# A change to a kernel

A Trainium2 kernel in raw Bass. Each change is traced through the code before it is run; then its result is given, and at the end why.

## The inputs

From the reference program:

~~~python
kernel_name = 'mk_cond_resid_d2_seqx_r2_b4e9fa'
~~~

The reference program's inputs, by name, type and shape:

~~~text
x: float32 [8, 512, 512]
cond_256: float32 [8, 128]
mask_SxS_bk1: bool [512, 512]
L0_cond_Wq: float32 [512, 512]
L0_cond_Wk: float32 [512, 512]
L0_cond_Wv: float32 [512, 512]
L0_cond_Wo: float32 [512, 512]
L0_cond_rms_scale: float32 [512]
L0_cond_Wc: float32 [1024, 128]
L0_cond_bc: float32 [1024]
L1_cond_q_right: float32 [4, 128]
L1_cond_spectral_gate: float32 [1, 1, 1, 128]
~~~

## The kernel

This version passes the check below. Parts that the changes do not touch are left out, as marked.

~~~python
from contextlib import ExitStack
import concourse.bass as bass
from concourse import mybir
ALU = mybir.AluOpType
ACT = mybir.ActivationFunctionType
AX_X = mybir.AxisListType.X
F32 = mybir.dt.float32
F32R = mybir.dt.float32r
BF16 = mybir.dt.bfloat16
U8 = mybir.dt.uint8
P = 128
B, S, E = 8, 512, 512
H, D = 16, 32
C = 128
KC = E // P
TC = S // P
HG = P // D
NG = H // HG
U = B * NG
TILES = TC * HG
N = U * TILES
RING, SLOTS = 12, HG + 1
EARLY = ((4, range(0, 3)), (5, range(3, 6)), (6, range(6, 9)))
EARLY_END = 9
SCORE_AHEAD, MASK_AHEAD, EXP_AHEAD = 7, 5, 2
SCORE_BANKS, TURN_BANKS = 3, 3
ALL, HALVES = tuple(range(TC)), ((0, 1), (2, 3))
GROUPS = [(u, ALL) for u in range(U - 2)] + [(u, half) for half in HALVES for u in (U - 2, U - 1)]
V = len(GROUPS)
ORDER = [(v, u, i, c) for v, (u, chunks) in enumerate(GROUPS) for i in range(HG) for c in chunks]
SIZE = [HG * len(chunks) for _, chunks in GROUPS]
FIRST = [sum(SIZE[:v]) for v in range(V + 1)]
KIND = ["early"] * NG + ["whole"] * (U - 2 - NG) + ["half"] * 4
GROUP_OF = {(u, c): v for v, (u, chunks) in enumerate(GROUPS) for c in chunks}
VALUES_AT = {"early": 1, "whole": 1, "half": 1}
INVERT_AT = {'early': 2, 'whole': 0, 'half': 0}
SPREAD_AT = {"half": 1}
SCALE_OUT_AT = {'early': 2, 'whole': 1, 'half': 2}
NORM_AT = {'early': 6, 'whole': 3, 'half': 4}
HI_AT = {"half": 6}
LO_AT = {'half': 6}
MASKS = {'early': (1, 1, 1, 1, 0, 4, 0, 0, 2, 2, 0, 0, 2, 0, 2, 0), 'whole': (2, 1, 1, 0, 0, 3, 1, 1, 1, 0, 2, 1, 1, 1, 1, 0), 'half': (0, 1, 2, 2, 1, 1, 1, 0)}
EXPS = {'early': (0, 4, 2, 1, 1, 2, 0, 0, 0, 1, 1, 1, 0, 1, 1, 1), 'whole': (0, 5, 2, 0, 0, 0, 2, 0, 2, 1, 0, 0, 3, 1, 0, 0), 'half': (0, 2, 1, 1, 1, 2, 0, 1)}
BY_ACT = {'early': '0111011110011001', 'whole': '0101010101010101', 'half': '01010011'}
BY_ACT = "".join(BY_ACT[kind] for kind in KIND)
CHUNKS, LATE = TC * B - 3, (TC * B - 3, TC * B - 2, TC * B - 1)
POOL_GROUPS, LATE_X = V - 5, TC * (B - 1)
PROJECT_AT = {m: [(m + NG, at) for at in (3, 4, 4, 6, 6, 8, 9, 10, 10, 12, 13, 14)] for m in range(CHUNKS - 3)}
PROJECT_AT[CHUNKS - 3] = [(V - 4, at) for at in (3, 3, 4, 4, 4, 4, 5, 5, 5, 6, 6, 7)]
# ... lines 50 to 52 left out
LATE_SHIFTS = {V - 4: (V - 4 - NG,), V - 3: (V - 3 - NG, LATE_X), V - 2: (LATE_X + 1, LATE_X + 2), V - 1: (LATE_X + 3,)}
SQUARE = {(m + NG + 1, 0): m for m in range(CHUNKS - 1)} | {(V - 1, 2): CHUNKS - 1}
RESCALE = {(m + NG + 1, 1): m for m in range(CHUNKS - 1)} | {(V - 1, 2): CHUNKS - 1}
RESIDUAL = {(m + NG + 1, 1 if m < CHUNKS - 3 else 3): m for m in range(CHUNKS - 1)} | {(V - 1, 6): CHUNKS - 1}
WARM = 10
MASKED = 1e30
QSCALE = -float(D) ** -0.5
RMS_EPS, NORM_EPS = 1e-6, 1e-8
def f32(ap):
    return ap.bitcast(F32)
class Rows:
    def __init__(self, nc, ctx, scr):
        self.q = ctx.enter_context(nc.sbuf_tensor("q_rows", [P, 2, HG, S], F32R))
        self.k = ctx.enter_context(nc.sbuf_tensor("k_rows", [P, 2, HG, S], F32R))
        self.q_in = [ctx.enter_context(nc.semaphore(f"q_in{i}")) for i in range(2)]
        self.k_in = [ctx.enter_context(nc.semaphore(f"k_in{i}")) for i in range(2)]
        self.last_k_in = ctx.enter_context(nc.semaphore("last_k_in"))
        self.scr = scr
    def load_q(self, sp, u, r):
        sp.dma_start(f32(self.q[r * D:(r + 1) * D, u % 2]),
                     self.scr["q"][u, r % 2].rearrange("(i d) t -> d i t", d=D)).then_inc(self.q_in[u % 2], 16)
    def load_k(self, sp, u, r):
        sp.dma_start(f32(self.k_of(u)[r * D:(r + 1) * D]),
                     self.scr["k"][u, r // 2].rearrange("(i d) t -> d i t", d=D)).then_inc(
                         self.last_k_in if u == U - 1 else self.k_in[u % 2], 16)
    def k_of(self, u):
        return self.last_k if u == U - 1 else self.k[:, u % 2]
class Scores:
    def __init__(self, nc, ctx, rows, mask_bias, probs, score_ps):
        self.rows, self.mask_bias, self.probs, self.ps = rows, mask_bias, probs, score_ps
        self.den = ctx.enter_context(nc.sbuf_tensor("den", [P, 2, HG, TC], F32))
        self.least = ctx.enter_context(nc.sbuf_tensor("least", [P, 32], F32))
        self.scored, self.masked, self.exped, self.turned, self.inverted, self.spread, self.passed = [
            ctx.enter_context(nc.semaphore(n))
            for n in ("scored", "masked", "exped", "turned", "inverted", "spread", "passed")]
    def score(self, pe, n):
        v, u, i, c = ORDER[n]
        if n == FIRST[v]:
            pe.wait_ge(self.rows.q_in[u % 2], 64 * (u // 2 + 1))
            if u == U - 1:
                pe.wait_ge(self.rows.last_k_in, 64)
            else:
                pe.wait_ge(self.rows.k_in[u % 2], 64 * (u // 2 + 1))
        if n >= SCORE_BANKS:
            pe.wait_ge(self.masked, n - SCORE_BANKS + 1)
        pe.matmul(self.ps[:, n % SCORE_BANKS, :], self.rows.q[:, u % 2, i, c * P:(c + 1) * P], self.rows.k_of(u)[:, i, :],
                  start=True, stop=True).then_inc(self.scored, 1)
    def mask(self, dve, n):
        v, u, i, c = ORDER[n]
        dve.wait_ge(self.scored, n + 1)
        if n >= RING:
            dve.wait_ge(self.turned, n - RING + 1)
        dve.sem_inc(self.passed, 1)
        dve.tensor_tensor_reduce(self.probs[:, n % RING, :], self.ps[:, n % SCORE_BANKS, :], self.mask_bias[:, c, :], 1.0,
                                 3e38, ALU.add, ALU.min, self.least[:, n % 32:n % 32 + 1]).then_inc(self.masked, 1)
    def exp(self, act, n):
        v, u, i, c = ORDER[n]
        act.wait_ge(self.masked, n + 1)
        if n == FIRST[v] and v >= 2:
            act.wait_ge(self.inverted, v - 1)
        act.activation(self.probs[:, n % RING, :], self.probs[:, n % RING, :], ACT.Exp,
                       bias=self.least[:, n % 32:n % 32 + 1], scale=-1.0,
                       accum_out=self.den[:, v % 2, i, c:c + 1]).then_inc(self.exped, 1)
def projections(nc, held, block, banks, xT, wT, scr, raw, setup, rows, scores, late, done, wo_hi, wo_lo, mask, condT,
                cond, wcT, bc, rms_scale, q_right, gate, mod_scr, mask_bias, rot, ident):
    with ExitStack() as ctx:
        def sb(name, shape, dt):
            return ctx.enter_context(nc.sbuf_tensor(name, shape, dt))
        def sem(name):
            return held.enter_context(nc.semaphore(name))
        x_raw = [raw[:, 0], raw[:, 1]]
        w_raw = [raw[:, 2], raw[:, 3]]
        w_hi = [sb(f"w_hi_{n}", [P, KC, E], F32R) for n in "qkv"] + [wo_hi]
        w_lo = [sb(f"w_lo_{n}", [P, KC, E], F32R) for n in "qkv"] + [wo_lo]
        x_hi = sb("x_hi", [P, 2, KC, S], F32R)
        x_lo = sb("x_lo", [P, 2, KC, S], F32R)
        qk_hi = [late[:, j, :].bitcast(F32R) for j in range(4)]
        qk_lo = [late[:, 4 + j, :].bitcast(F32R) for j in range(4)]
        v_out = sb("v_out", [P, 4, E], F32)
# ... lines 132 to 150 left out
        mod = sb("mod", [B, 2 * E], F32)
        neg_half = sb("neg_half", [P, 1], F32)
        left = w_raw[0].rearrange("p k (i d) -> p k i d", i=4)
        right = w_raw[1].rearrange("p k (j d) -> p k j d", j=4)
# ... lines 155 to 169 left out
        x_hi_ready, x_lo_ready = sem("x_hi_ready"), sem("x_lo_ready")
        v_copied = sem("v_copied")
        qk_hi_ready = sem("qk_hi_ready")
        projected, qk_lo_ready, v_stored, qk_stored, mod_stored = done
        VT, QKT = TC, 2 * NG
        TASKS = VT + QKT
        W_ORDER = (2, 0, 1, 3)
        LOADED = 16 * 8
        @block.sync
        def _(sp):
            def load_x(b, p):
                sp.dma_start(x_raw[p], xT[b].rearrange("(k p) t -> p k t", p=P)).then_inc(x_in[p], 16)
            def load_w(n):
                sp.dma_start(w_raw[n % 2], wT[W_ORDER[n]].rearrange("(k p) e -> p k e", p=P)).then_inc(w_in[n % 2], 16)
# ... lines 184 to 194 left out
            sp.dma_start(quat[:, 8:12, :], q_right.partition_broadcast(P)).then_inc(loaded, 16)
            sp.dma_start(gate_b[:, :], gate.partition_broadcast(P)).then_inc(loaded, 16)
            sp.dma_start(wc[:, :], wcT).then_inc(loaded, 16)
            sp.dma_start(bc8[:, :], bc.partition_broadcast(B)).then_inc(loaded, 16)
            sp.dma_start(rms8[:, :], rms_scale.partition_broadcast(B)).then_inc(loaded, 16)
            load_x(1, 1)
            sp.wait_ge(second_lo, KC)
            load_w(3)
            def store_v(b, c):
                sp.wait_ge(v_copied, VT * b + c + 1)
                sp.dma_start(scr["v"][b, c], v_out[:, c, :]).then_inc(v_stored[c], 16)
            def store_qk(b, which, g):
                sp.wait_ge(qk_lo_ready, QKT * b + NG * which + g + 1)
                to = scr["qk"[which]][b * NG + g]
                sp.dma_start(to[0], late[:, g, :]).then_inc(qk_stored[g], 16)
                sp.dma_start(to[1], late[:, 4 + g, :]).then_inc(qk_stored[g], 16)
            def batch(b, p, more, unit=None):
                for c in range(TC):
                    store_v(b, c)
                    if unit == 1:
                        rows.load_q(sp, 1, c)
                        rows.load_k(sp, 1, c)
                if more:
                    if not (isinstance(b, int) and b == 0):
                        sp.wait_ge(x_lo_ready, b)
                    load_x(b + 2, p)
                for which in range(2):
                    if unit == 0 and which == 1:
                        sp.wait_ge(mod_ready, 1)
                        sp.dma_start(mod_scr, mod[:, :]).then_inc(mod_stored, 16)
                        sp.wait_ge(rot_ready, 1)
                        sp.wait_ge(x_lo_ready, B - 1)
                        for g in range(2):
                            sp.wait_ge(qk_stored[g], 64)
                    for g in range(NG):
                        store_qk(b, which, g)
                        if unit == 0 and which == 1:
                            rows.load_q(sp, 0, g)
                            rows.load_k(sp, 0, g)
# ... lines 234 to 241 left out
        def _(act):
            def split_w(n):
                act.wait_ge(w_in[n % 2], 16)
                act.activation(w_hi[W_ORDER[n]][:, :, :], w_raw[n % 2], ACT.Copy).then_inc(w_hi_ready, 1)
            def split_x(b, p):
                act.wait_ge(x_in[p], 8 * (b + p))
                if not (isinstance(b, int) and b < 2):
                    act.wait_ge(projected, TASKS * (b - 1))
                act.activation(x_hi[:, p], x_raw[p], ACT.Copy).then_inc(x_hi_ready, 1)
            def batch(b, p, more, first=False, last=False):
                for c in range(VT):
                    act.wait_ge(projected, TASKS * b + c + 1)
                    if not first:
                        act.wait_ge(v_stored[c], 16 * b)
                    act.activation(v_out[:, c, :], proj[:, c, :], ACT.Copy).then_inc(v_copied, 1)
                if first:
                    split_w(2)
                for m in range(QKT):
                    act.wait_ge(projected, TASKS * b + VT + m + 1)
                    if not (first and m < 4):
                        act.wait_ge(qk_stored[m % 4], 64 * b + 32 * (m // 4))
                    act.activation(qk_hi[m % 4], proj[:, m % 4, :], ACT.Copy,
                                   scale=QSCALE if m < NG else 1.0).then_inc(qk_hi_ready, 1)
                    if first and m == NG - 1:
                        act.wait_ge(loaded, LOADED)
                        act.activation(c_sig[:, :], cT[:, :], ACT.Exp, scale=-1.0).then_inc(sig_exp, 1)
                    if m == (NG if first else 1) and more:
                        split_x(b + 1, 1 - p)
                    for after, tiles in EARLY:
                        for n in tiles if last and m == after + 1 else ():
                            scores.exp(act, n)
            act.dma_start(x_raw[0][:, 0], xT[0, 0:P, :]).then_inc(first_x_in[0], 16)
            for k in range(KC):
                act.wait_ge(first_w_in[k], 16)
                act.activation(w_hi[2][:, k], w_raw[0][:, k], ACT.Copy).then_inc(first_hi, 1)
                act.wait_ge(first_x_in[k], 16)
                act.activation(x_hi[:, 0, k], x_raw[0][:, k], ACT.Copy).then_inc(first_hi, 1)
# ... lines 279 to 288 left out
            def split_w(n):
                dve.wait_ge(w_hi_ready, n - 1)
                dve.tensor_tensor(w_lo[W_ORDER[n]][:, :, :], w_raw[n % 2], f32(w_hi[W_ORDER[n]][:, :, :]),
                                  ALU.subtract).then_inc(w_lo_ready, 1)
            def split_x(b, p):
                dve.wait_ge(x_hi_ready, b)
                dve.tensor_tensor(x_lo[:, p], x_raw[p], f32(x_hi[:, p]), ALU.subtract).then_inc(x_lo_ready, 1)
            done = [0]
            def link(ins):
                done[0] += 1
                ins.then_inc(dve_step, 1)
                dve.wait_ge(dve_step, done[0])
# ... lines 301 to 313 left out
            def batch(b, p, more, first=False, last=False):
                for m in range(QKT):
                    dve.wait_ge(qk_hi_ready, QKT * b + m + 1)
                    dve.scalar_tensor_tensor(qk_lo[m % 4], proj[:, m % 4, :], QSCALE if m < NG else 1.0,
                                             late[:, m % 4, :], ALU.mult, ALU.subtract).then_inc(qk_lo_ready, 1)
                    if first and m == NG - 1:
                        mask_and_gate()
                    if m == (NG if first else 1) and more:
                        split_x(b + 1, 1 - p)
                    if last and m == 0:
                        dve.wait_ge(rot_ready, 1)
                    for after, tiles in EARLY:
                        for n in tiles if last and m == after else ():
                            scores.mask(dve, n)
# ... lines 328 to 351 left out
        def _(pe):
            def warm():
                pe.wait_ge(warm_set, 1)
                for _ in range(WARM):
                    last = pe.matmul(banks[:, 7, :], mask_bias[:, 0, 0:P], mask_bias[:, 0, :], start=True, stop=True)
                last.then_inc(warmed, 1)
            def first_values():
                for k in range(KC):
                    for way, hi_count, lo_count in ((0, 2, 0), (1, 2, 1), (2, 2, 2)) if k < KC - 1 else ():
                        pe.wait_ge(first_hi, 2 * k + hi_count)
                        if lo_count:
                            pe.wait_ge(first_lo, 2 * k + lo_count)
                        for c in range(VT):
                            x_part, w_part = x_lo if way == 2 else x_hi, w_lo if way == 1 else w_hi
                            pe.matmul(proj[:, c, :], x_part[:, 0, k, c * P:(c + 1) * P], w_part[2][:, k, :],
                                      start=(k == 0 and way == 0), stop=False)
                pe.wait_ge(first_lo, 2 * KC)
                for c in range(VT):
                    t = slice(c * P, (c + 1) * P)
                    pe.matmul(proj[:, c, :], x_hi[:, 0, KC - 1, t], w_hi[2][:, KC - 1, :], start=False, stop=False)
                    pe.matmul(proj[:, c, :], x_hi[:, 0, KC - 1, t], w_lo[2][:, KC - 1, :], start=False, stop=False)
                    pe.matmul(proj[:, c, :], x_lo[:, 0, KC - 1, t], w_hi[2][:, KC - 1, :], start=False,
                              stop=True).then_inc(projected, 1)
            def passes(out, hi, lo, other_hi, other_lo, second=False):
                for k in range(KC):
                    if second:
                        pe.wait_ge(second_lo, k + 1)
                    pe.matmul(out, hi(k), other_hi(k), start=(k == 0), stop=False)
                    pe.matmul(out, hi(k), other_lo(k), start=False, stop=False)
                    last = pe.matmul(out, lo(k), other_hi(k), start=False, stop=(k == KC - 1))
                last.then_inc(projected, 1)
            def batch(b, p, first=False, last=False):
                if first:
                    first_values()
                for c in range(VT) if not first else ():
                    if c == 0:
                        pe.wait_ge(x_lo_ready, b)
                    pe.wait_ge(qk_lo_ready, QKT * b - 4 + c + 1)
                    t = slice(c * P, (c + 1) * P)
                    passes(proj[:, c, :], lambda k: x_hi[:, p, k, t], lambda k: x_lo[:, p, k, t],
                           lambda k: w_hi[2][:, k, :], lambda k: w_lo[2][:, k, :])
                for m in range(QKT):
                    if m < 4:
                        pe.wait_ge(v_copied, VT * b + m + 1)
                    else:
                        pe.wait_ge(qk_lo_ready, QKT * b + m - 3)
                    w = m // NG
                    if first and m == NG:
                        pe.wait_ge(w_lo_ready, 1)
                    e = slice((m % NG) * P, (m % NG + 1) * P)
                    passes(proj[:, m % 4, :], lambda k: w_hi[w][:, k, e], lambda k: w_lo[w][:, k, e],
                           lambda k: x_hi[:, p, k, :], lambda k: x_lo[:, p, k, :], second=first and m == 0)
                    for after, tiles in EARLY:
                        for n in tiles if last and m == after else ():
                            if n == 0:
                                pe.wait_ge(mod_ready, 1)
                            scores.score(pe, n)
# ... lines 409 to 421 left out
        def _(pool):
            done = [0]
            def link(ins):
                done[0] += 1
                ins.then_inc(pool_step, 1)
                pool.wait_ge(pool_step, done[0])
# ... lines 428 to 472 left out
            for i in range(4):
                last = pool.tensor_scalar(rot[:, i, i, :], rot[:, i, i, :], 1.0, 1.0, ALU.mult, ALU.add)
            last.then_inc(rot_ready, 1)
def attention(nc, held, block, banks, x, scr, rows, scores, late, late_x, done, mod_scr, out, rot, ident, wo_hi, wo_lo):
    with ExitStack() as ctx:
        def sb(name, shape, dt=F32):
            return ctx.enter_context(nc.sbuf_tensor(name, shape, dt))
        def sem(name):
            return held.enter_context(nc.semaphore(name))
        probs, den = scores.probs, scores.den
        scored, masked, exped, turned = scores.scored, scores.masked, scores.exped, scores.turned
        inverted, spread, passed = scores.inverted, scores.spread, scores.passed
        projected, qk_lo_ready, v_stored, qk_stored, mod_stored = done
        values_and_k = sb("v_sb", [P, 2, TC, E], F32R)
        v_sb = f32(values_and_k[:, :, :, :])
        turned_probs = sb("turned_probs", [P, SLOTS, TC, S])
        inv = sb("inv", [P, HG, TC])
        inv_d = sb("inv_d", [P, TC, HG, D])
        inv_T = sb("inv_T", [P, S])
        o_T = sb("o_T", [P, S])
        o_hi = sb("o_hi", [P, 2, NG, S], F32R)
        o_lo = sb("o_lo", [P, 2, NG, S], F32R)
        mod = sb("mod_b", [P, 2, 2 * E])
        x_s = late[:, 4:6, :]
        scaled = sb("scaled", [P, E])
        junk = sb("junk", [P, E], BF16)
# ... lines 499 to 505 left out
        acc = late[:, 6:8, :]
        turn_ps, value_ps, y_ps = [banks[:, j, :] for j in (0, 1, 4)], banks[:, 2, :], banks[:, 3, :]
        late_ps = banks[:, 5:8, :]
        v_in = [sem(f"v_in{i}") for i in range(2)]
        mod_in = [sem(f"mod_in{i}") for i in range(2)]
        x_in = [sem(f"xc_in{i}") for i in range(2)]
        stored = [sem(f"stored{i}") for i in range(2)]
# ... lines 513 to 526 left out
        PLACES = []
# ... lines 528 to 532 left out
        PLACE = {what: at for at, what in enumerate(PLACES)}
        def by_act(n):
            return BY_ACT[n] == "1"
        def outs(eng, n):
            return BY_ACT[:n + 1].count("1" if eng == "act" else "0")
        def turn_bank(what, n):
            return turn_ps[PLACE[what, n] % TURN_BANKS]
        def bank_free(pe, what, n):
            at = PLACE[what, n] - TURN_BANKS
            kind, n = PLACES[at] if at >= 0 else (None, 0)
            if kind == "scale":
                pe.wait_ge(scale_out, n + 1)
            elif kind == "tile" and by_act(n):
                pe.wait_ge(out_act, outs("act", n))
            elif kind == "tile":
                pe.wait_ge(out_dve, outs("dve", n))
        def span(chunks):
            return slice(chunks[0] * P, (chunks[-1] + 1) * P)
        def take_waits(eng):
            eng.sem_inc(passed, 1)
        def rotation_products(eng, to, chunk):
            return eng.tensor_tensor(to.rearrange("p j (i d) -> p j i d", i=4), rot[:, :, :, :],
                                     chunk.rearrange("p (j d) -> p j d", j=4).unsqueeze(2).to_broadcast([P, 4, 4, C]),
                                     ALU.mult)
        rows.last_k = values_and_k[:, 0]
# ... lines 558 to 564 left out
        def x_of(m):
            return late_x[:, m % TC] if m >= LATE_X else x_s[:, m % 2]
        def y_of(m):
            return y_ps if m < CHUNKS else late_ps[:, m - CHUNKS, :]
        @block.sync
        def _(sp):
            def load_unit(u):
                if u >= 2:
                    sp.wait_ge(scored, TILES * (u - 1))
                for r in range(4):
                    rows.load_q(sp, u, r)
                    if u < U - 1:
                        rows.load_k(sp, u, r)
            def load_v(b):
                if b >= 2:
                    sp.wait_ge(valued, NG * (b - 1))
                sp.dma_start(v_sb[:, b % 2], scr["v"][b].rearrange("c p e -> p c e")).then_inc(v_in[b % 2], 16)
            def load_mod(b):
                if b >= 2:
                    sp.wait_ge(summed, TC * (b - 1))
                sp.dma_start(mod[:, b % 2], mod_scr[b].partition_broadcast(P)).then_inc(mod_in[b % 2], 16)
            def load_x(b, c):
                if TC * b + c >= 2:
                    sp.wait_ge(rotated, TC * b + c - 1)
                sp.dma_start(x_s[:, c % 2], x[b, c * P:(c + 1) * P, :]).then_inc(x_in[c % 2], 16)
            def store(m):
                b, c = m // TC, m % TC
                sp.wait_ge(rotated, m + 1)
                sp.dma_start(out[b, c * P:(c + 1) * P, :], acc[:, c % 2]).then_inc(stored[c % 2], 16)
            for j in range(4):
                sp.wait_ge(v_stored[j], 16 * B)
            load_v(0)
            for j in range(4):
                sp.wait_ge(qk_stored[j], 16 * 4 * B)
            sp.wait_ge(mod_stored, 16)
            for v, (u, chunks) in enumerate(GROUPS):
                b, g = u // NG, u % NG
                if NG <= v < NG + LATE_X:
                    load_x(v // NG - 1, v % NG)
                if v >= NG + 2:
                    store(v - NG - 2)
# ... lines 606 to 608 left out
                    sp.wait_ge(valued, NG * (B - 1))
                    for r in range(4):
                        rows.load_k(sp, U - 1, r)
                if g == 0:
                    load_mod(b)
                if g == 1 and b + 1 < B:
                    load_v(b + 1)
                if v == V - 5:
                    for c in range(TC):
                        sp.dma_start(late_x[:, c], x[B - 1, c * P:(c + 1) * P, :]).then_inc(late_in[c], 16)
            store(CHUNKS - 1)
            for j, m in enumerate(LATE):
# ... lines 621 to 627 left out
        def _(pe):
# ... lines 629 to 637 left out
            def turn_scale(v):
                pe.wait_ge(spread, v + 1)
                bank_free(pe, "scale", v)
                for c in GROUPS[v][1]:
                    last = pe.transpose(turn_bank("scale", v)[:, c * P:(c + 1) * P],
                                        inv_d[:, c].rearrange("p i d -> p (i d)"), ident[:, :])
                last.then_inc(scale_turned, 1)
            def values(v, part):
# ... lines 646 to 649 left out
                if part == 0:
                    if v == 0:
                        pe.wait_ge(qk_lo_ready, 2 * NG * B)
                    pe.wait_ge(out_act, outs("act", FIRST[v + 1] - 1))
                    pe.wait_ge(out_dve, outs("dve", FIRST[v + 1] - 1))
                    if v > 0:
                        pe.wait_ge(normed if v <= POOL_GROUPS else o_ready, v)
                for i in range(HG):
                    h = HG * g + i
                    last = pe.matmul(value_ps[i * D:(i + 1) * D, cols], v_sb[:, b % 2, part, h * D:(h + 1) * D],
                                     turned_probs[:, (HG * u + i) % SLOTS, part, cols],
                                     start=(part == 0), stop=(part == TC - 1))
                if part == TC - 1:
                    last.then_inc(valued, 1)
            def project(m, part):
                b, c = m // TC, m % TC
                k, way = part // 3, part % 3
                if way == 0:
                    pe.wait_ge(o_ready, GROUP_OF[NG * b + k, c] + 1)
                if part == 0 and 0 < m < CHUNKS:
                    pe.wait_ge(scaled_ready, m)
                if part == 0 and m >= CHUNKS:
                    pe.wait_ge(masked, N)
                t = slice(c * P, (c + 1) * P)
                left = o_lo if way == 2 else o_hi
                right = wo_lo if way == 1 else wo_hi
                last = pe.matmul(y_of(m), left[:, b % 2, k, t], right[:, k, :], start=(part == 0), stop=(part == 11))
                if part == 11:
                    last.then_inc(y_ready, 1)
            for n, (v, u, i, c) in enumerate(ORDER):
                t = n - FIRST[v]
# ... lines 681 to 683 left out
                    turn_scale(v - 1)
                if EARLY_END <= n + SCORE_AHEAD < N:
                    scores.score(pe, n + SCORE_AHEAD)
                for m, places in PROJECT_AT.items():
                    for part, (group, at) in enumerate(places):
                        if FIRST[group] + at == n:
                            project(m, part)
# ... lines 691 to 705 left out
        def _(dve):
            def invert(v):
                dve.wait_ge(exped, FIRST[v + 1])
                chunks = slice(GROUPS[v][1][0], GROUPS[v][1][-1] + 1)
                if v > 0:
                    dve.wait_ge(spread, v)
                dve.reciprocal(inv[:, :, chunks], den[:, v % 2, :, chunks]).then_inc(inverted, 1)
            def move_out(n):
                v, u, i, c = ORDER[n]
                h = HG * u + i
                dve.wait_ge(turned, n + 1)
                if h >= SLOTS:
                    dve.wait_ge(valued, GROUP_OF[(h - SLOTS) // HG, c] + 1)
                dve.tensor_copy(turned_probs[:, h % SLOTS, :, c * P:(c + 1) * P],
                                turn_bank("tile", n).rearrange("p (j t) -> p j t", j=TC)).then_inc(out_dve, 1)
            def norm(v):
                cols = span(GROUPS[v][1])
                dve.wait_ge(valued, v + 1)
                dve.wait_ge(scale_out, v + 1)
                if v > 0:
                    dve.wait_ge(o_ready, v)
                to = o_T if v < POOL_GROUPS else value_ps
                dve.tensor_tensor(to[:, cols], value_ps[:, cols], inv_T[:, cols], ALU.mult).then_inc(normed, 1)
            def split_lo(v):
                u, chunks = GROUPS[v]
                b, g, cols = u // NG, u % NG, span(chunks)
                dve.wait_ge(o_hi_ready, v + 1)
                dve.tensor_tensor(o_lo[:, b % 2, g, cols], value_ps[:, cols], f32(o_hi[:, b % 2, g, cols]),
                                  ALU.subtract).then_inc(o_ready, 1)
            def rescale(m):
                b = m // TC
                if m % TC == 0:
                    dve.wait_ge(mod_in[b % 2], 16 * (b // 2 + 1))
                dve.wait_ge(squared, m + 1)
                if m > 0:
                    dve.wait_ge(summed, m)
                dve.tensor_tensor(scaled[:, :], y_of(m), mod[:, b % 2, E:], ALU.mult).then_inc(scaled_ready, 1)
            def residual(m):
                c = m % TC
                dve.wait_ge(scaled_ready, m + 1)
                dve.wait_ge(rstd_ready, m + 1)
                dve.wait_ge(shifted, m + 1)
                dve.scalar_tensor_tensor(x_of(m), scaled[:, :], rstd[:, c % 2:c % 2 + 1], x_of(m),
                                         ALU.mult, ALU.add).then_inc(summed, 1)
            def late_rescale(j):
                y = y_of(LATE[j])
                dve.wait_ge(late_squared, j + 1)
                dve.tensor_tensor(y, y, mod[:, 1, E:], ALU.mult).then_inc(late_scaled, 1)
            def late_residual(j):
                y = y_of(LATE[j])
                dve.wait_ge(late_scaled, j + 1)
                dve.wait_ge(late_rstd_ready, j + 1)
                dve.wait_ge(shifted, LATE[j] + 1)
                dve.scalar_tensor_tensor(y, y, late_rstd[:, j:j + 1], x_of(LATE[j]), ALU.mult, ALU.add).then_inc(
                    late_summed, 1)
            def late_products(j):
                dve.wait_ge(turned, N)
                dve.wait_ge(late_summed, j + 1)
                rotation_products(dve, late_mix[j], y_of(LATE[j])).then_inc(late_mixed, 1)
            for c in range(TC):
                dve.wait_ge(v_stored[c], 16 * B)
            masks = MASK_AHEAD
            for n, (v, u, i, c) in enumerate(ORDER):
                t = n - FIRST[v]
# ... lines 770 to 772 left out
                    if EARLY_END <= masks < N:
                        scores.mask(dve, masks)
                    masks += 1
                if (v, t) in RESCALE:
                    rescale(RESCALE[v, t])
                if (v, t) in RESIDUAL:
                    residual(RESIDUAL[v, t])
# ... lines 780 to 803 left out
        def _(act):
# ... lines 805 to 813 left out
            def spread_inverse(v):
                chunks = slice(GROUPS[v][1][0], GROUPS[v][1][-1] + 1)
                act.wait_ge(inverted, v + 1)
                act.wait_ge(scale_turned, v)
                act.activation(inv_d[:, chunks], inv[:, :, chunks].rearrange("p i c -> p c i").unsqueeze(3)
                               .to_broadcast([P, len(GROUPS[v][1]), HG, D]), ACT.Copy).then_inc(spread, 1)
            def move_scale(v):
                cols = span(GROUPS[v][1])
                act.wait_ge(scale_turned, v + 1)
                if v > 0:
                    act.wait_ge(normed, v)
                act.activation(inv_T[:, cols], turn_bank("scale", v)[:, cols], ACT.Copy).then_inc(scale_out, 1)
            def split_hi(v):
                u, chunks = GROUPS[v]
                b, g, cols = u // NG, u % NG, span(chunks)
                act.wait_ge(normed, v + 1)
                act.activation(o_hi[:, b % 2, g, cols], value_ps[:, cols], ACT.Copy).then_inc(o_hi_ready, 1)
# ... lines 831 to 839 left out
            def late_square(j):
                act.wait_ge(y_ready, LATE[j] + 1)
                act.wait_ge(squared, CHUNKS)
                if j > 0:
                    act.wait_ge(late_squared, j)
                act.activation(junk[:, :], y_of(LATE[j]), ACT.Square,
                               accum_out=late_sum_sq[:, j:j + 1]).then_inc(late_squared, 1)
            for c in range(TC):
                act.wait_ge(v_stored[c], 16 * B)
            exps = EXP_AHEAD
            for n, (v, u, i, c) in enumerate(ORDER):
                t = n - FIRST[v]
# ... lines 852 to 878 left out
            def spread_inverse(u):
                pool.wait_ge(inverted, u + 1)
                if u > 0:
                    pool.wait_ge(scale_turned, u)
                pool.tensor_copy(inv_d[:, :, :, :], inv[:, :, :].rearrange("p i c -> p c i").unsqueeze(3)
                                 .to_broadcast([P, TC, HG, D])).then_inc(spread, 1)
# ... lines 885 to 914 left out
            def late_rms(j):
                to = late_rstd[:, j:j + 1]
                pool.wait_ge(late_squared, j + 1)
                pool.tensor_scalar(to, late_sum_sq[:, j:j + 1], 1.0 / E, RMS_EPS, ALU.mult, ALU.add).then_inc(late_mean, 1)
                pool.wait_ge(late_mean, j + 1)
                pool.tensor_tensor(to, to, neg_half[:, :], ALU.pow).then_inc(late_rstd_ready, 1)
# ... lines 921 to 955 left out
def program(nc, x, xT, cond, condT, mask, wT, rms_scale, wcT, bc, q_right, gate, out):
    scr = {n: nc.dram_tensor(f"{n}_scratch", (B * NG, 2, P, S), F32, kind="Internal").ap() for n in "qk"}
    scr["v"] = nc.dram_tensor("v_scratch", (B, TC, P, E), F32, kind="Internal").ap()
    mod_scr = nc.dram_tensor("mod_scratch", (B, 2 * E), F32, kind="Internal").ap()
    with ExitStack() as ctx:
        wo_hi = ctx.enter_context(nc.sbuf_tensor("wo_hi", [P, KC, E], F32R))
        wo_lo = ctx.enter_context(nc.sbuf_tensor("wo_lo", [P, KC, E], F32R))
        mask_bias = ctx.enter_context(nc.sbuf_tensor("mask_bias", [P, TC, S], BF16))
        rot = ctx.enter_context(nc.sbuf_tensor("rot", [P, 4, 4, C], F32))
        ident = ctx.enter_context(nc.sbuf_tensor("ident", [P, P], F32))
        with nc.sbuf_tensor("raw", [P, 4, KC, S], F32) as raw:
            pass
        with nc.sbuf_tensor("over_q_and_k", [P, 3, KC, S], F32), nc.sbuf_tensor("late_x", [P, TC, E], F32) as late_x:
            pass
        rows = Rows(nc, ctx, scr)
        late = ctx.enter_context(nc.sbuf_tensor("late", [P, 8, 512], F32))
        with nc.sbuf_tensor("setup", [P, RING * S], F32) as setup:
            pass
        probs = ctx.enter_context(nc.sbuf_tensor("probs", [P, RING, S], F32))
        banks = ctx.enter_context(nc.psum_tensor("banks", [P, 8, 512], F32))
        scores = Scores(nc, ctx, rows, mask_bias, probs, banks[:, 8 - SCORE_BANKS:8, :])
        projected, qk_lo_ready, mod_stored = [ctx.enter_context(nc.semaphore(n))
                                              for n in ("projected", "qk_lo_ready", "mod_stored")]
        v_stored = [ctx.enter_context(nc.semaphore(f"v_stored{i}")) for i in range(4)]
        qk_stored = [ctx.enter_context(nc.semaphore(f"qk_stored{i}")) for i in range(4)]
        done = projected, qk_lo_ready, v_stored, qk_stored, mod_stored
        block = ctx.enter_context(nc.Block())
        projections(nc, ctx, block, banks, xT, wT, scr, raw, setup, rows, scores, late, done, wo_hi, wo_lo, mask,
                    condT, cond, wcT, bc, rms_scale, q_right, gate, mod_scr, mask_bias, rot, ident)
        attention(nc, ctx, block, banks, x, scr, rows, scores, late, late_x, done, mod_scr, out, rot, ident, wo_hi, wo_lo)
def kernel(**inputs):
    import numpy as np
    import concourse.bacc as bacc
    from concourse.bass_utils import run_bass_kernel_spmd
    def laid(a):
        return np.ascontiguousarray(a)
    nc = bacc.Bacc("TRN2", target_bir_lowering=False, num_devices=1)
    x, cond = np.asarray(inputs["x"]), np.asarray(inputs["cond_256"])
    arrays = {
        "x": laid(x),
        "xT": laid(x.transpose(0, 2, 1)),
        "cond": laid(cond.reshape(-1)),
        "condT": laid(cond.T),
        "mask": laid(np.asarray(inputs["mask_SxS_bk1"]).view(np.int32)),
        "wqT": laid(np.asarray(inputs["L0_cond_Wq"]).T),
        "wkT": laid(np.asarray(inputs["L0_cond_Wk"]).T),
        "wvT": laid(np.asarray(inputs["L0_cond_Wv"]).T),
        "woT": laid(np.asarray(inputs["L0_cond_Wo"]).T),
        "rms_scale": laid(inputs["L0_cond_rms_scale"]),
        "wcT": laid(np.asarray(inputs["L0_cond_Wc"]).T),
        "bc": laid(inputs["L0_cond_bc"]),
        "q_right": laid(np.asarray(inputs["L1_cond_q_right"]).reshape(-1)),
        "gate": laid(np.asarray(inputs["L1_cond_spectral_gate"]).reshape(-1)),
    }
    dram = {n: nc.dram_tensor(f"in_{n}", a.shape, mybir.dt.from_np(a.dtype), kind="ExternalInput").ap()
            for n, a in arrays.items()}
    out = nc.dram_tensor("out_0", (B, S, E), F32, kind="ExternalOutput").ap()
    program(nc, dram["x"], dram["xT"], dram["cond"], dram["condT"], dram["mask"],
            [dram["wqT"], dram["wkT"], dram["wvT"], dram["woT"]], dram["rms_scale"], dram["wcT"], dram["bc"],
            dram["q_right"], dram["gate"], out)
    r = run_bass_kernel_spmd(nc, [{f"in_{n}": a for n, a in arrays.items()}], core_ids=[0])
    return r.results[0]["out_0"]
~~~

## The check

Each version is built for the chip and then run in the instruction-level simulator with its race detector on. The run must end, and the outputs must be finite and agree with the reference within bounds. A version can fail by a data race, a semaphore race, a deadlock, NaN or inf, wrong values, a read of memory that it has not written, or a refusal by the build. The simulator fills memory that was never written with NaN and refuses most reads of bytes that still belong to an earlier tile. The race detector takes semaphore waits and drains, with what follows from them, as order. Queue order serves between TensorE's matmuls and transposes, except in the row-tile case below; on another engine it does not order a compute instruction's write after an earlier compute instruction's read, whatever the distance. It also counts as data races, when nothing orders them, two engines on one PSUM bank and 32-partition quadrant, reads included; two matmuls from different row tiles of one tiling mode into one bank and quadrant; and two Pool instructions in which different Q7 cores both read or both write the same 16 partitions, the cores being counted from each operand's start partition. A wait on an engine's compute instruction covers its earlier compute instructions. Most reads of SBUF or PSUM bytes last written under another tensor's name are refused, padding included.

## Change 1, to the kernel above

~~~diff
--- before.py
+++ after.py
@@ -33,16 +33,18 @@
 KIND = ["early"] * NG + ["whole"] * (U - 2 - NG) + ["half"] * 4
 GROUP_OF = {(u, c): v for v, (u, chunks) in enumerate(GROUPS) for c in chunks}
 VALUES_AT = {"early": 1, "whole": 1, "half": 1}
-INVERT_AT = {'early': 2, 'whole': 0, 'half': 0}
+INVERT_AT = {'early': 0, 'whole': 0, 'half': 0}
 SPREAD_AT = {"half": 1}
-SCALE_OUT_AT = {'early': 2, 'whole': 1, 'half': 2}
-NORM_AT = {'early': 6, 'whole': 3, 'half': 4}
+SCALE_OUT_AT = {'early': 1, 'whole': 1, 'half': 2}
+NORM_AT = {'early': 3, 'whole': 3, 'half': 4}
 HI_AT = {"half": 6}
 LO_AT = {'half': 6}
-MASKS = {'early': (1, 1, 1, 1, 0, 4, 0, 0, 2, 2, 0, 0, 2, 0, 2, 0), 'whole': (2, 1, 1, 0, 0, 3, 1, 1, 1, 0, 2, 1, 1, 1, 1, 0), 'half': (0, 1, 2, 2, 1, 1, 1, 0)}
-EXPS = {'early': (0, 4, 2, 1, 1, 2, 0, 0, 0, 1, 1, 1, 0, 1, 1, 1), 'whole': (0, 5, 2, 0, 0, 0, 2, 0, 2, 1, 0, 0, 3, 1, 0, 0), 'half': (0, 2, 1, 1, 1, 2, 0, 1)}
-BY_ACT = {'early': '0111011110011001', 'whole': '0101010101010101', 'half': '01010011'}
+MASKS = {'early': (2, 1, 1, 0, 0, 3, 1, 1, 1, 0, 2, 1, 1, 1, 1, 0), 'whole': (2, 1, 1, 0, 0, 3, 1, 1, 1, 0, 2, 1, 1, 1, 1, 0), 'half': (0, 1, 2, 2, 1, 1, 1, 0)}
+EXPS = {'early': (0, 5, 2, 0, 0, 0, 2, 0, 2, 1, 0, 0, 3, 1, 0, 0), 'whole': (0, 5, 2, 0, 0, 0, 2, 0, 2, 1, 0, 0, 3, 1, 0, 0), 'half': (0, 2, 1, 1, 1, 2, 0, 1)}
+BY_ACT = {'early': '0101010101010101', 'whole': '0101010101010101', 'half': '01010011'}
 BY_ACT = "".join(BY_ACT[kind] for kind in KIND)
+HELD_AT = {c: [(c, at) for at in (3, 4, 4, 6, 6, 8, 9, 10, 10, 12, 13, 14)] for c in range(TC)}
+HELD_OUT = {(c + 1, 1): c for c in range(TC)}
 CHUNKS, LATE = TC * B - 3, (TC * B - 3, TC * B - 2, TC * B - 1)
 POOL_GROUPS, LATE_X = V - 5, TC * (B - 1)
 PROJECT_AT = {m: [(m + NG, at) for at in (3, 4, 4, 6, 6, 8, 9, 10, 10, 12, 13, 14)] for m in range(CHUNKS - 3)}
@@ -113,8 +115,19 @@
         act.activation(self.probs[:, n % RING, :], self.probs[:, n % RING, :], ACT.Exp,
                        bias=self.least[:, n % 32:n % 32 + 1], scale=-1.0,
                        accum_out=self.den[:, v % 2, i, c:c + 1]).then_inc(self.exped, 1)
-def projections(nc, held, block, banks, xT, wT, scr, raw, setup, rows, scores, late, done, wo_hi, wo_lo, mask, condT,
-                cond, wcT, bc, rms_scale, q_right, gate, mod_scr, mask_bias, rot, ident):
+class Kept:
+    def __init__(self, nc, ctx):
+        def sb(name, shape, dt):
+            return ctx.enter_context(nc.sbuf_tensor(name, shape, dt))
+        self.o_hi = sb("o_hi", [P, 2, NG, S], F32R)
+        self.o_lo = sb("o_lo", [P, 2, NG, S], F32R)
+        self.values = sb("v_sb", [P, 2, TC, E], F32R)
+        self.mod = sb("mod_b", [P, 2, 2 * E], F32)
+        self.x_hi, self.x_lo = self.o_hi, self.o_lo
+        self.w_hi_q, self.w_hi_v = self.values[:, 0], self.values[:, 1]
+        self.w_lo_v = self.mod[:, :, :].rearrange("p b (k e) -> p (b k) e", e=E).bitcast(F32R)
+def projections(nc, held, block, banks, xT, wT, scr, raw, setup, rows, scores, late, kept, done, wo_hi, wo_lo, mask,
+                condT, cond, wcT, bc, rms_scale, q_right, gate, mod_scr, mask_bias, rot, ident):
     with ExitStack() as ctx:
         def sb(name, shape, dt):
             return ctx.enter_context(nc.sbuf_tensor(name, shape, dt))
@@ -122,10 +135,9 @@
             return held.enter_context(nc.semaphore(name))
         x_raw = [raw[:, 0], raw[:, 1]]
         w_raw = [raw[:, 2], raw[:, 3]]
-        w_hi = [sb(f"w_hi_{n}", [P, KC, E], F32R) for n in "qkv"] + [wo_hi]
-        w_lo = [sb(f"w_lo_{n}", [P, KC, E], F32R) for n in "qkv"] + [wo_lo]
-        x_hi = sb("x_hi", [P, 2, KC, S], F32R)
-        x_lo = sb("x_lo", [P, 2, KC, S], F32R)
+        w_hi = [kept.w_hi_q, sb("w_hi_k", [P, KC, E], F32R), kept.w_hi_v, wo_hi]
+        w_lo = [sb("w_lo_q", [P, KC, E], F32R), sb("w_lo_k", [P, KC, E], F32R), kept.w_lo_v, wo_lo]
+        x_hi, x_lo = kept.x_hi, kept.x_lo
         qk_hi = [late[:, j, :].bitcast(F32R) for j in range(4)]
         qk_lo = [late[:, 4 + j, :].bitcast(F32R) for j in range(4)]
         v_out = sb("v_out", [P, 4, E], F32)
@@ -210,8 +222,9 @@
                 sp.dma_start(to[1], late[:, 4 + g, :]).then_inc(qk_stored[g], 16)
             def batch(b, p, more, unit=None):
                 for c in range(TC):
-                    store_v(b, c)
-                    if unit == 1:
+                    if unit != 1:
+                        store_v(b, c)
+                    else:
                         rows.load_q(sp, 1, c)
                         rows.load_k(sp, 1, c)
                 if more:
@@ -249,7 +262,8 @@
                     act.wait_ge(projected, TASKS * (b - 1))
                 act.activation(x_hi[:, p], x_raw[p], ACT.Copy).then_inc(x_hi_ready, 1)
             def batch(b, p, more, first=False, last=False):
-                for c in range(VT):
+                tiles_of_v = 0 if last else VT
+                for c in range(tiles_of_v):
                     act.wait_ge(projected, TASKS * b + c + 1)
                     if not first:
                         act.wait_ge(v_stored[c], 16 * b)
@@ -257,7 +271,7 @@
                 if first:
                     split_w(2)
                 for m in range(QKT):
-                    act.wait_ge(projected, TASKS * b + VT + m + 1)
+                    act.wait_ge(projected, TASKS * b + tiles_of_v + m + 1)
                     if not (first and m < 4):
                         act.wait_ge(qk_stored[m % 4], 64 * b + 32 * (m // 4))
                     act.activation(qk_hi[m % 4], proj[:, m % 4, :], ACT.Copy,
@@ -383,15 +397,17 @@
             def batch(b, p, first=False, last=False):
                 if first:
                     first_values()
-                for c in range(VT) if not first else ():
-                    if c == 0:
-                        pe.wait_ge(x_lo_ready, b)
+                if not first:
+                    pe.wait_ge(x_lo_ready, b)
+                for c in range(VT) if not (first or last) else ():
                     pe.wait_ge(qk_lo_ready, QKT * b - 4 + c + 1)
                     t = slice(c * P, (c + 1) * P)
                     passes(proj[:, c, :], lambda k: x_hi[:, p, k, t], lambda k: x_lo[:, p, k, t],
                            lambda k: w_hi[2][:, k, :], lambda k: w_lo[2][:, k, :])
                 for m in range(QKT):
-                    if m < 4:
+                    if m < 4 and last:
+                        pe.wait_ge(qk_lo_ready, QKT * b - 4 + m + 1)
+                    elif m < 4:
                         pe.wait_ge(v_copied, VT * b + m + 1)
                     else:
                         pe.wait_ge(qk_lo_ready, QKT * b + m - 3)
@@ -473,7 +489,8 @@
             for i in range(4):
                 last = pool.tensor_scalar(rot[:, i, i, :], rot[:, i, i, :], 1.0, 1.0, ALU.mult, ALU.add)
             last.then_inc(rot_ready, 1)
-def attention(nc, held, block, banks, x, scr, rows, scores, late, late_x, done, mod_scr, out, rot, ident, wo_hi, wo_lo):
+def attention(nc, held, block, banks, x, scr, rows, scores, late, late_x, kept, done, mod_scr, out, rot, ident, wo_hi,
+              wo_lo):
     with ExitStack() as ctx:
         def sb(name, shape, dt=F32):
             return ctx.enter_context(nc.sbuf_tensor(name, shape, dt))
@@ -483,16 +500,14 @@
         scored, masked, exped, turned = scores.scored, scores.masked, scores.exped, scores.turned
         inverted, spread, passed = scores.inverted, scores.spread, scores.passed
         projected, qk_lo_ready, v_stored, qk_stored, mod_stored = done
-        values_and_k = sb("v_sb", [P, 2, TC, E], F32R)
+        values_and_k = kept.values
         v_sb = f32(values_and_k[:, :, :, :])
         turned_probs = sb("turned_probs", [P, SLOTS, TC, S])
         inv = sb("inv", [P, HG, TC])
         inv_d = sb("inv_d", [P, TC, HG, D])
         inv_T = sb("inv_T", [P, S])
         o_T = sb("o_T", [P, S])
-        o_hi = sb("o_hi", [P, 2, NG, S], F32R)
-        o_lo = sb("o_lo", [P, 2, NG, S], F32R)
-        mod = sb("mod_b", [P, 2, 2 * E])
+        o_hi, o_lo, mod = kept.o_hi, kept.o_lo, kept.mod
         x_s = late[:, 4:6, :]
         scaled = sb("scaled", [P, E])
         junk = sb("junk", [P, E], BF16)
@@ -506,6 +521,7 @@
         acc = late[:, 6:8, :]
         turn_ps, value_ps, y_ps = [banks[:, j, :] for j in (0, 1, 4)], banks[:, 2, :], banks[:, 3, :]
         late_ps = banks[:, 5:8, :]
+        held_made, held_copied, held_stored = sem("held_made"), sem("held_copied"), sem("held_stored")
         v_in = [sem(f"v_in{i}") for i in range(2)]
         mod_in = [sem(f"mod_in{i}") for i in range(2)]
         x_in = [sem(f"xc_in{i}") for i in range(2)]
@@ -578,6 +594,8 @@
             def load_v(b):
                 if b >= 2:
                     sp.wait_ge(valued, NG * (b - 1))
+                if b == B - 1:
+                    sp.wait_ge(held_stored, 16 * TC)
                 sp.dma_start(v_sb[:, b % 2], scr["v"][b].rearrange("c p e -> p c e")).then_inc(v_in[b % 2], 16)
             def load_mod(b):
                 if b >= 2:
@@ -591,14 +609,19 @@
                 b, c = m // TC, m % TC
                 sp.wait_ge(rotated, m + 1)
                 sp.dma_start(out[b, c * P:(c + 1) * P, :], acc[:, c % 2]).then_inc(stored[c % 2], 16)
+            def store_held(c):
+                sp.wait_ge(held_copied, c + 1)
+                sp.dma_start(scr["v"][B - 1, c], scaled[:, :]).then_inc(held_stored, 16)
             for j in range(4):
-                sp.wait_ge(v_stored[j], 16 * B)
+                sp.wait_ge(v_stored[j], 16 * (B - 1))
             load_v(0)
             for j in range(4):
                 sp.wait_ge(qk_stored[j], 16 * 4 * B)
             sp.wait_ge(mod_stored, 16)
             for v, (u, chunks) in enumerate(GROUPS):
                 b, g = u // NG, u % NG
+                if 1 <= v <= NG:
+                    store_held(v - 1)
                 if NG <= v < NG + LATE_X:
                     load_x(v // NG - 1, v % NG)
                 if v >= NG + 2:
@@ -609,9 +632,13 @@
                     sp.wait_ge(valued, NG * (B - 1))
                     for r in range(4):
                         rows.load_k(sp, U - 1, r)
-                if g == 0:
+                if v == NG:
+                    sp.wait_ge(held_made, TC)
+                    load_v(1)
+                    load_mod(0)
+                if g == 0 and b > 0:
                     load_mod(b)
-                if g == 1 and b + 1 < B:
+                if g == 1 and 0 < b < B - 1:
                     load_v(b + 1)
                 if v == V - 5:
                     for c in range(TC):
@@ -661,11 +688,25 @@
                                      start=(part == 0), stop=(part == TC - 1))
                 if part == TC - 1:
                     last.then_inc(valued, 1)
+            def held_values(c, part):
+                k, way = part // 3, part % 3
+                if part == 0 and c == 0:
+                    pe.wait_ge(qk_lo_ready, 2 * NG * B)
+                if part == 0 and c > 0:
+                    pe.wait_ge(held_copied, c)
+                left = kept.x_lo if way == 2 else kept.x_hi
+                right = kept.w_lo_v if way == 1 else kept.w_hi_v
+                last = pe.matmul(y_ps, left[:, (B - 1) % 2, k, c * P:(c + 1) * P], right[:, k, :],
+                                 start=(part == 0), stop=(part == 11))
+                if part == 11:
+                    last.then_inc(held_made, 1)
             def project(m, part):
                 b, c = m // TC, m % TC
                 k, way = part // 3, part % 3
                 if way == 0:
                     pe.wait_ge(o_ready, GROUP_OF[NG * b + k, c] + 1)
+                if part == 0 and m == 0:
+                    pe.wait_ge(held_copied, TC)
                 if part == 0 and 0 < m < CHUNKS:
                     pe.wait_ge(scaled_ready, m)
                 if part == 0 and m >= CHUNKS:
@@ -684,6 +725,10 @@
                     turn_scale(v - 1)
                 if EARLY_END <= n + SCORE_AHEAD < N:
                     scores.score(pe, n + SCORE_AHEAD)
+                for held_c, places in HELD_AT.items():
+                    for part, place in enumerate(places):
+                        if place == (v, t):
+                            held_values(held_c, part)
                 for m, places in PROJECT_AT.items():
                     for part, (group, at) in enumerate(places):
                         if FIRST[group] + at == n:
@@ -732,8 +777,15 @@
                 dve.wait_ge(o_hi_ready, v + 1)
                 dve.tensor_tensor(o_lo[:, b % 2, g, cols], value_ps[:, cols], f32(o_hi[:, b % 2, g, cols]),
                                   ALU.subtract).then_inc(o_ready, 1)
+            def held_out(c):
+                dve.wait_ge(held_made, c + 1)
+                if c > 0:
+                    dve.wait_ge(held_stored, 16 * c)
+                dve.tensor_copy(scaled[:, :], y_ps).then_inc(held_copied, 1)
             def rescale(m):
                 b = m // TC
+                if m == 0:
+                    dve.wait_ge(held_stored, 16 * TC)
                 if m % TC == 0:
                     dve.wait_ge(mod_in[b % 2], 16 * (b // 2 + 1))
                 dve.wait_ge(squared, m + 1)
@@ -763,7 +815,8 @@
                 dve.wait_ge(late_summed, j + 1)
                 rotation_products(dve, late_mix[j], y_of(LATE[j])).then_inc(late_mixed, 1)
             for c in range(TC):
-                dve.wait_ge(v_stored[c], 16 * B)
+                dve.wait_ge(v_stored[c], 16 * (B - 1))
+            dve.wait_ge(mod_stored, 16)
             masks = MASK_AHEAD
             for n, (v, u, i, c) in enumerate(ORDER):
                 t = n - FIRST[v]
@@ -773,6 +826,8 @@
                     if EARLY_END <= masks < N:
                         scores.mask(dve, masks)
                     masks += 1
+                if (v, t) in HELD_OUT:
+                    held_out(HELD_OUT[v, t])
                 if (v, t) in RESCALE:
                     rescale(RESCALE[v, t])
                 if (v, t) in RESIDUAL:
@@ -845,7 +900,8 @@
                 act.activation(junk[:, :], y_of(LATE[j]), ACT.Square,
                                accum_out=late_sum_sq[:, j:j + 1]).then_inc(late_squared, 1)
             for c in range(TC):
-                act.wait_ge(v_stored[c], 16 * B)
+                act.wait_ge(v_stored[c], 16 * (B - 1))
+            act.wait_ge(mod_stored, 16)
             exps = EXP_AHEAD
             for n, (v, u, i, c) in enumerate(ORDER):
                 t = n - FIRST[v]
@@ -973,6 +1029,7 @@
             pass
         probs = ctx.enter_context(nc.sbuf_tensor("probs", [P, RING, S], F32))
         banks = ctx.enter_context(nc.psum_tensor("banks", [P, 8, 512], F32))
+        kept = Kept(nc, ctx)
         scores = Scores(nc, ctx, rows, mask_bias, probs, banks[:, 8 - SCORE_BANKS:8, :])
         projected, qk_lo_ready, mod_stored = [ctx.enter_context(nc.semaphore(n))
                                               for n in ("projected", "qk_lo_ready", "mod_stored")]
@@ -980,9 +1037,10 @@
         qk_stored = [ctx.enter_context(nc.semaphore(f"qk_stored{i}")) for i in range(4)]
         done = projected, qk_lo_ready, v_stored, qk_stored, mod_stored
         block = ctx.enter_context(nc.Block())
-        projections(nc, ctx, block, banks, xT, wT, scr, raw, setup, rows, scores, late, done, wo_hi, wo_lo, mask,
+        projections(nc, ctx, block, banks, xT, wT, scr, raw, setup, rows, scores, late, kept, done, wo_hi, wo_lo, mask,
                     condT, cond, wcT, bc, rms_scale, q_right, gate, mod_scr, mask_bias, rot, ident)
-        attention(nc, ctx, block, banks, x, scr, rows, scores, late, late_x, done, mod_scr, out, rot, ident, wo_hi, wo_lo)
+        attention(nc, ctx, block, banks, x, scr, rows, scores, late, late_x, kept, done, mod_scr, out, rot, ident, wo_hi,
+                  wo_lo)
 def kernel(**inputs):
     import numpy as np
     import concourse.bacc as bacc
~~~

### Trace

1. The hunks in order.
 - Schedules: 'early' INVERT_AT, SCALE_OUT_AT, NORM_AT, MASKS, EXPS and BY_ACT become copies of 'whole'. HELD_AT and HELD_OUT are new.
 - `Kept`: o_hi, o_lo, v_sb and mod_b become outer tensors. x_hi/x_lo alias o_hi/o_lo, w_hi_q/w_hi_v alias v_sb[:,0]/v_sb[:,1], and w_lo_v aliases mod_b.
 - projections: weight lists, SP skips `store_v` for unit 1, and ACT and PE skip V for the last batch.
 - attention: semaphores held_made, held_copied, held_stored. SP gets `store_held`, with load_v(1) and load_mod(0) moved to v == NG. PE gets `held_values` in bank 3 (y_ps), DVE gets `held_out` into `scaled`, and the v_stored counts fall to 7 batches. DVE and ACT gain a mod_stored wait.
 - program: Kept is allocated after probs.

2. Space and shapes. Projections lost w_hi q, v, w_lo v (24 KiB) and x_hi, x_lo (32 KiB), 56 KiB in all. Kept holds 16 + 16 + 16 + 8 = 56 KiB, and attention loses the same 56 KiB. Neither scope grows. o_hi is [P,2,NG,S] with NG = KC = 4, so it fits x_hi. mod_b [P,2,1024] regrouped with e=512 gives b stride 1024 = 2 x 512, which merges to [P,4,512]. Each alias is a view of one named tensor, so the later matmul reads bytes written under that name. The operands stay F32R in SBUF and the output is one 2 KiB fp32 bank.

3. Schedule sums. 'early' MASKS now gives 2+1+1+3+1+1+1+2+1+1+1+1 = 16 and EXPS gives 5+2+2+2+1+3+1 = 16. BY_ACT is 16 long. First trips: masks starts at 5; n=0 passes 5,6, n=1 passes 7, n=2 passes 8, all below EARLY_END, and n=5 masks 9,10,11. PE scored 11 at n=4 (n+7). EXPS at n=1 passes 2..6, n=2 passes 7,8, n=6 does 9,10. Counts agree with EARLY.

4. Last batch, b=7. PE waits `x_lo_ready, b` = 7, and split_x runs for 1..7, so it is reached. Do banks 0-3 still hold batch 6? `pe.wait_ge(qk_lo_ready, QKT * b - 4 + m + 1)` gives 53..56, the DVE reads of batch 6's m=4..7, which follow ACT's reads through qk_hi_ready. ACT waits `TASKS * b + tiles_of_v + m + 1` = 84 + m + 1. PE makes 7x12 + 8 = 92 increments, so m=7 waits for 92. The count fits.

5. SP in batch 7. Does load_q(1), no longer behind store_v, outrun its sources? Its call for unit 0 already waited `x_lo_ready, B - 1`, rot_ready and qk_stored[0..1] >= 64. Batch 0 puts q and k, two DMAs each, on qk_stored[1]: 4x16 = 64, and ACT's `qk_stored[m % 4], 64 * b + 32 * (m // 4)` keeps later ones from filling the count. The raw slots underneath were finished with by x_lo_ready 7 and rot_ready. Which batch gets which unit is partly left out; the 7 in the wait fits unit 0 at batch 6.

6. Is w_hi_q overwritten while q projections run? load_v(0) writes v_sb[:,0] after only `v_stored[j], 16 * (B - 1)` = 112. But SP has earlier passed store_qk(7,1,3): `QKT * b + NG * which + g + 1` = 56+4+3+1 = 64. That qk_lo_ready follows every projection matmul. Ordered.

7. Held values, first trip. At (0,3) PE waits qk_lo_ready 64, so ACT and DVE have left bank 3. Twelve parts, k = part//3, cover hi·hi, hi·lo, lo·hi with start at 0 and stop at 11. Part 11 at (0,14) gives held_made 1. DVE at (1,1), n=17, waits held_made 1, copies bank 3 to `scaled`, held_copied 1. PE's c=1 at (1,3) waits held_copied 1. Thus PE never writes bank 3 beside the DVE read.
 Could PE and DVE wait on each other? DVE at n=17 has passed masks up to 5+16+3-1 = 23, scored at PE n=16, before PE stops at n=19. No cycle.

8. Middle and last trips. c=2: DVE at (3,1) waits held_stored 32, from store_held(0) and (1), issued by SP at v=1 and v=2. c=3: (4,1) waits held_stored 48; project(0) at (4,3) waits held_copied 4. Each store waits its copy and each copy the previous store's 16, so one DMA is in flight on held_stored at once. rescale(0) at (5,1) waits held_stored 64 before overwriting `scaled`. load_v(7) waits 64 before reading scr["v"][7]. The Trainium skill's page "DMA: Bandwidth & Descriptors" says only the full increment means the data landed, and these waits are for full counts.

9. Does SP stall on store_held starve loads? Which unit is loaded at which v is left out (606-608). Unit u needs scored 16*(u-1). Even with load_unit(v+1) after store_held(v-1), v=2's load of unit 3 follows DVE n=33, while PE first wants unit 3 at n=41. For v=4, `held_made, TC` is met at PE n=62, before load_v(1). values(4) comes during group 5 and rescale(0) at (5,1), so these loads block nothing earlier on PE or DVE.
 Counts of loads: before the loop load_v(0); v=4 load_v(1), load_mod(0), load_mod(1); g==1 for b=1..6 loads 2..7. Every batch is loaded once.

10. Overwrites of the kept data. x_hi[:,1] is needed until (3,14); o_hi[:,1] is first written for group 4, after normed 5, itself after valued 5 from PE's values(4), later in PE order than held_values(3). A wait on an engine's compute instruction covers its earlier compute instructions. All closed.

11. New aliasing of scope-local tensors. turned_probs (40 KiB) now starts where w_hi_k, w_lo_q, w_lo_k (24 KiB) and v_out (24-32 KiB) lie, then the left-out tensors. move_out follows `turned`, hence PE's weight reads. v_out's DMA reads end with v_stored 112; none exists for batch 7. The projections' `mod`, read by the DMA to mod_scr, is covered by `dve.wait_ge(mod_stored, 16)` and ACT's twin. Pool's reads of setup data precede rot_ready, which DVE waits on before masking tile 0 and which reaches ACT through masked.
 `scaled` moves to about 46-48 KiB; its first write at (1,1) lies behind the same waits. Pool's opening instructions in attention are left out, so an early Pool write over moved bytes cannot be tested.

12. Weighing. No printed line leaves a write unordered or a count unmet. The riskiest new access is SP's load_v(0) over w_hi_q, closed by `sp.wait_ge(qk_lo_ready, QKT * b + NG * which + g + 1)` at 64; next is load_v(1)/load_mod(0) over w_hi_v/w_lo_v, closed by `sp.wait_ge(held_made, TC)`. What remains is the left-out layout of small tensors, which could hide a race. The forecast is a pass.

Verdict before the run: it passes the check (chance of passing: 80 in 100).

### Result

The version passed the check.

## Why change 1 passed

A near version deadlocked:

~~~text
DeadlockException: Deadlock detected!
simulate(): machine quiescent with 43 timeline(s) still parked — deadlock:
  core 0 I-13132: parked on SemWait { wait: SyncWait { sync_type: semaphore, id: 108, ant_name: Some("turned"), wait_mode: sem_ge_imm, wait_value: Some(1), wait_reg: None }, receive_overhead_ns: 35 }
  core 0 I-1612: parked on SemWait { wait: SyncWait { sync_type: semaphore, id: 106, ant_name: Some("masked"), wait_mode: sem_ge_imm, wait_value: Some(1), wait_reg: None }, receive_overhead_ns: 29 }
~~~

From that version to this one:

~~~diff
--- before.py
+++ after.py
@@ -222,6 +222,4 @@
                 sp.dma_start(to[1], late[:, 4 + g, :]).then_inc(qk_stored[g], 16)
             def batch(b, p, more, unit=None):
-                if unit == 1:
-                    sp.wait_ge(x_lo_ready, B)
                 for c in range(TC):
                     if unit != 1:
~~~

The place that could most easily have broken is SP's batch with `unit == 1`. With `store_v` gone, SP goes straight to `rows.load_q(sp, 1, c)`. Nothing further is needed there. If unit 0 belongs to the batch before, as the 7 in its wait suggests (the call sites are left out), its loads already sit behind `sp.wait_ge(x_lo_ready, B - 1)`, `rot_ready` and `qk_stored[g]` at 64.

The near version put `sp.wait_ge(x_lo_ready, B)` there. The printed increments of `x_lo_ready` come from `split_x(b + 1, 1 - p)` for batches 1 to 7. PE's `pe.wait_ge(x_lo_ready, b)` for batch 7 fits that count, so the semaphore ends at 7 and a wait for 8 never passes.

SP then issues no `store_qk(7, 0, 0)`. ACT at m=4 needs `qk_stored[0]` at 64·7 + 32 = 480 and stops. DVE at m=4 needs `qk_hi_ready` 56 + 5 = 61 and stops before `scores.mask(dve, 0)`. Hence `masked` never reaches 1, and so `turned` never reaches 1: the two values that the parked waits shown ask for. The `masked` wait fits PE's score(3) at m=5, which waits for `n - SCORE_BANKS + 1` = 1; ACT has stopped before exp(0), and DVE before move_out(0), so the wait on `turned` is in none of the lines printed. The message does not name SP's wait.

The rule is from the code: a wait's value must not exceed the increments made.

On a chip. No chip run of this version is shown, and a pass in the simulator leaves that open.

The trace in hindsight. The forecast was right. Steps 4 and 5 decided it: step 4 counted `split_x` for 1..7, and step 5 named `x_lo_ready, B - 1` as the wait already ahead of unit 1's loads. That is exactly the count the near version exceeded by one.

Recounted: 92 for `projected`, 64 for `qk_lo_ready`, tile 23 masked by DVE n=17, 56 KiB moved.

Steps 5 and 9 rested partly on left-out call sites and loads. Step 11 left Pool's opening instructions open; the result settles that doubt for the simulator only.

To carry over. When a semaphore wait is added or removed beside a special-cased first or last batch, count the increments the semaphore ever gets: a batch handled by another path, here batch 0 of `x_lo_ready`, leaves the total one below the number of batches.
